# A change to a kernel

A Trainium2 kernel in raw Bass. Each change is traced through the code before it is run; then its result is given, and at the end why.

## The inputs

From the reference program:

~~~python
kernel_name = 'mk_sandwich_d1_jaxref_r8_9cdc19'
_drawn_inputs = setup_inputs
def setup_inputs(seed: int=0):
    np.random.seed(seed)
    _w = jnp.asarray
    def _L0_attn_setup():
        import jax, jax.numpy as jnp
        import numpy as np
        EPS = 1e-08
        def rms_norm(x, scale):
            d = x.shape[-1]
            norm = jnp.linalg.norm(x, ord=2, axis=-1, keepdims=True)
            rms = norm * d ** (-0.5)
            return scale * (x / (rms + EPS))
        key = jax.random.key(seed)
        ks = jax.random.split(key, 4)
        B, N, C, H = (2, 256, 128, 16)
        hd = C // H
        x = jax.random.normal(ks[0], (B, N, C), dtype=jnp.float32)
        Wqkv = jax.random.normal(ks[1], (C, 3 * C), dtype=jnp.float32) * C ** (-0.5)
        Wproj = jax.random.normal(ks[2], (C, C), dtype=jnp.float32) * C ** (-0.5)
        bproj = jnp.zeros((C,), dtype=jnp.float32)
        q_scale = jnp.ones((hd,), dtype=jnp.float32)
        k_scale = jnp.ones((hd,), dtype=jnp.float32)
        return {'x': x, 'Wqkv': Wqkv, 'Wproj': Wproj, 'bproj': bproj, 'q_scale': q_scale, 'k_scale': k_scale}
    _L0_attn_in = _L0_attn_setup()
    def _L0_ffn_setup():
        import jax, jax.numpy as jnp
        import numpy as np
        E, K = (8, 2)
        DM, DE = (128, 352)
        B, S = (1, 256)
        EPS = 1e-06
        def _rmsnorm(x, w):
            var = jnp.mean(jnp.square(x), axis=-1, keepdims=True)
            return x * jax.lax.rsqrt(var + EPS) * w
        key = jax.random.key(seed)
        kx, kg, k1, k2, k3 = jax.random.split(key, 5)
        def kaiming_uniform(k, shape, fan_in):
            bound = 1.0 / np.sqrt(fan_in)
            return jax.random.uniform(k, shape, jnp.float32, -bound, bound)
        return {'x': jax.random.normal(kx, (B, S, DM), jnp.float32), 'gate_w': kaiming_uniform(kg, (E, DM), DM), 'rms_w': jnp.ones((DM,), jnp.float32), 'W1': kaiming_uniform(k1, (E, DE, DM), DE * DM), 'W2': kaiming_uniform(k2, (E, DE, DM), DE * DM), 'W3': kaiming_uniform(k3, (E, DM, DE), DM * DE)}
    _L0_ffn_in = _L0_ffn_setup()
    _d = {'L0_attn_x': _L0_attn_in['x'], 'L0_attn_Wqkv': _L0_attn_in['Wqkv'], 'L0_attn_Wproj': _L0_attn_in['Wproj'], 'L0_attn_bproj': _L0_attn_in['bproj'], 'L0_attn_q_scale': _L0_attn_in['q_scale'], 'L0_attn_k_scale': _L0_attn_in['k_scale'], 'L0_ffn_gate_w': _L0_ffn_in['gate_w'], 'L0_ffn_rms_w': _L0_ffn_in['rms_w'], 'L0_ffn_W1': _L0_ffn_in['W1'], 'L0_ffn_W2': _L0_ffn_in['W2'], 'L0_ffn_W3': _L0_ffn_in['W3']}
    _x0 = _d['L0_attn_x']
    _d['L0_attn_x'] = jax.random.normal(jax.random.fold_in(jax.random.key(seed), 1), (4, 512, 128), dtype=_x0.dtype)
    del _x0
    return _d
def setup_inputs(seed=0):
    import zlib
    import numpy as np
    out = dict(_drawn_inputs(seed))
    spreads = {'L0_attn_bproj': (0.0, 0.1),
     'L0_attn_q_scale': (1.0, 0.2),
     'L0_attn_k_scale': (1.0, 0.2),
     'L0_ffn_rms_w': (1.0, 0.6)}
    factors = {'L0_ffn_gate_w': 47.621, 'L0_ffn_W1': 44.297, 'L0_ffn_W2': 43.579, 'L0_ffn_W3': 43.438}
    for name, (base, spread) in spreads.items():
        noise = np.random.default_rng([zlib.crc32(name.encode()), seed]).standard_normal(out[name].shape)
        drawn = base * np.exp(spread * noise) if base else spread * noise
        out[name] = jnp.asarray(drawn.astype(out[name].dtype))
    for name, factor in factors.items():
        out[name] = (out[name] * factor).astype(out[name].dtype)
    return out
~~~

## The kernel

This version passes the check below. Parts that the changes do not touch are left out, as marked.

~~~python
import concourse.bass as bass
from concourse import mybir
from contextlib import ExitStack
F32 = mybir.dt.float32
F16 = mybir.dt.float16
U32 = mybir.dt.uint32
ALU = mybir.AluOpType
ACT = mybir.ActivationFunctionType
AX = mybir.AxisListType
P = 128
B, N, C = 4, 512, 128
T = N // P
H, HD = 16, 8
G = H // 4
E, DE = 8, 352
PARTS = [(0, 128), (128, 128), (256, 96)]
TILES = E * len(PARTS)
UNITS = G * T
SLOTS = TILES
SAFE = 80.0
MAGIC = 0x5F3759DF
LN_EPS, QK_EPS, FFN_EPS = 1e-5, 1e-8, 1e-6
SPAN = 14
def slot_of(unit):
    return unit * SPAN // UNITS
UNITS_OF = [[u for u in range(UNITS) if slot_of(u) == s] for s in range(SLOTS)]
GROUP_END = {slot_of(T * (g + 1)): g for g in range(G)}
GROUP_NORM = {s + 1: g for s, g in GROUP_END.items()}
MISC = {0: ["logits"], 3: ["xT"], 4: ["qkv0"], 5: ["qkv1"], 6: ["qkv2"], 7: ["qkv3"],
        SPAN + 2: ["aT", "proj"], SPAN + 3: ["stack0"], SPAN + 4: ["stack1"], SPAN + 5: ["stack2"],
        SPAN + 6: ["stack3"], SPAN + 7: ["yT"]}
for s, g in GROUP_NORM.items():
    MISC[s] = [f"oT{g}"] + MISC.get(s, [])
PREP_LN, PREP_XN, PREP_SQUARES, PREP_GUESS, PREP_ROOT, PREP_INV, PREP_NORM, PREP_HIGH, PREP_LOW = (
    2, 3, 8, 9, 10, 13, 14, 14, 15)
POST_Z, POST_X1, POST_V, POST_Y = SPAN + 3, SPAN + 4, SPAN + 5, SPAN + 6
ROUTE, FINAL = 3, 1
CUT = 2
PREP_USES = ["xT", "qkv0", "qkv1", "qkv2", "qkv3", "stack0", "stack1", "stack2", "stack3"]
ALL_USES = [name for slot in sorted(MISC) for name in MISC[slot]]
POST_USES = [name for name in ALL_USES if name not in PREP_USES]
N_PREP, N_ALL = len(PREP_USES), len(ALL_USES)
assert ALL_USES[0] == "logits"
CREDIT = 3
def upto(n):
    return n + CREDIT
def spread(ap, axis, n):
    shape = list(ap.shape)
    shape[axis] = n
    return ap.broadcast_to(shape)
class Uses:
    def __init__(self, b, prep):
        self.b, self.alone = b, b is None
        self.base = 0 if b is None else b * N_ALL + N_PREP - 1
        self.names = PREP_USES if b is None else ALL_USES if prep else POST_USES
    def __getitem__(self, name):
        if isinstance(self.b, int) and self.b == B:
            return self.base - N_PREP + self.names.index(name)
        return self.base + self.names.index(name)
class Steps:
    def __init__(self, eng, sem, b, per):
        self.eng, self.sem, self.b, self.per, self.n = eng, sem, b, per, 0
    def do(self, instruction):
        self.n += 1
        assert self.n <= self.per
        instruction.then_inc(self.sem, 1)
    def wait(self):
        self.eng.wait_ge(self.sem, self.b * self.per + self.n)
def layers(nc, x, wqkv, wproj, bproj, q_scale, k_scale, gate_wT, rms_w, w1T, w2T, w3T, out):
    with ExitStack() as ctx:
        def sb(name, shape, dt=F32):
            return ctx.enter_context(nc.sbuf_tensor(name, shape, dt))
        def sem(name):
            return ctx.enter_context(nc.semaphore(name))
# ... lines 75 to 123 left out
        PR = 8
# ... lines 125 to 141 left out
        y_split = sb("y_split", [P, 2, T, C], F16)
        yT = sb("yT", [P, B, 2 * N], F16)
        logit = sb("logit", [P, T, E])
        top = sb("top", [P, T, E])
        top_at = sb("top_at", [P, T, E], U32)
# ... lines 147 to 157 left out
        HR = 3
# ... lines 159 to 162 left out
        f_var = sb("f_var", [P, T])
        f_rstd = sb("f_rstd", [P, T])
        fn = sb("fn", [P, T, C])
        result = sb("result", [P, T, C])
        bank = [ctx.enter_context(nc.psum_tensor(f"bank{i}", [P, N], F32)) for i in range(8)]
        o_bank, misc = bank[2], bank[7]
        def score_banks(ffn):
            return bank[0:2] if ffn is not None else bank[0:2] + bank[3:5]
        up_banks = bank[3:5]
        def gate_banks(att):
            return bank[5:6] if att is not None else [bank[5], bank[0]]
        def down_banks(att):
            return bank[6:7] if att is not None else [bank[6], bank[1]]
# ... lines 176 to 196 left out
        s_route, s_yv, s_yrstd, s_yhigh = sem("route_steps"), sem("yv_ready"), sem("y_rstd"), sem("y_high")
        s_fpool = sem("final_pool_steps")
        s_fin, s_fvar, s_frstd, s_result, s_out = (
            sem(n) for n in ("final_steps", "final_var", "final_rstd", "result_ready", "out_written"))
        block = ctx.enter_context(nc.Block())
        def misc_bank(name, att):
            if att is None and name not in ("xT", "logits"):
                return bank[int(name[-1]) + (4 if name.startswith("stack") else 0)]
            return misc
        def uses_of(att, prep, slots):
            return Uses(B, True) if att is None else Uses(att, prep is not None)
        def wanted(name, att, ffn, prep):
            stage = ffn if name == "logits" else prep if name in PREP_USES else att
            return stage is not None
        def tile_of(ap, b, t):
            if isinstance(b, int):
                return ap[:, b * T + t, :]
            return ap[:, bass.ds(b * T + t, 1), :].rearrange("p a c -> p (a c)")
# ... lines 215 to 218 left out
        def some(b):
            return not isinstance(b, int) or b > 0
        def iterations(start, run, eng):
            start()
            run(0, None, 1, None, range(SLOTS))
            run(1, 0, 2, None, range(CUT))
            with eng.Fori(1, B - 1) as b:
                run(b, b - 1, b + 1, None, range(CUT, SLOTS))
                run(b + 1, b, None, b - 1, range(CUT))
            run(B - 1, B - 2, None, None, range(CUT, SLOTS))
            run(None, B - 1, None, B - 2, range(SLOTS))
        @block.sync
        def _(sp):
            rows = x.rearrange("b (t p) c -> p (b t) c", p=P)
            sp.dma_start(stream[:, 0:T, :], rows[:, 0:T, :]).then_inc(s_x0, 16)
            sp.dma_start(wqkv_sb[:, :], wqkv).then_inc(s_wqkv, 16)
            sp.dma_start(qs_sb[:, :], q_scale).then_inc(s_small, 16)
            sp.dma_start(ks_sb[:, :], k_scale).then_inc(s_small, 16)
            sp.dma_start(stream[:, T:B * T, :], rows[:, T:B * T, :]).then_inc(s_x, 16)
            sp.dma_start(wproj_sb[:, :], wproj).then_inc(s_attn_w, 16)
            sp.dma_start(bproj_sb[:, :], bproj).then_inc(s_attn_w, 16)
            sp.dma_start(rms_sb[:, :], rms_w).then_inc(s_attn_w, 16)
            sp.dma_start(gw[:, :], gate_wT).then_inc(s_ffn_w, 16)
            sp.dma_start(w_raw[:, 0, :], w1T).then_inc(s_ffn_w, 16)
            sp.dma_start(w_raw[:, 1, :], w2T).then_inc(s_ffn_w, 16)
            for i, (first, rows_i) in enumerate(PARTS):
                sp.dma_start(w3[0:rows_i, :, i, :],
                             w3T[:, first:first + rows_i, :].rearrange("e p m -> p e m")).then_inc(s_w3, 16)
            def store(b):
                sp.wait_ge(s_result, upto(b + 1))
                dst = out[b] if isinstance(b, int) else out[bass.ds(b, 1)].rearrange("a n c -> (a n) c")
                sp.dma_start(dst.rearrange("(t p) c -> p t c", p=P), result[:, :, :]).then_inc(s_out, 16)
            def run(att, ffn, prep, end, slots):
                if end is not None:
                    store(end)
            iterations(lambda: None, run, sp)
            store(B - 1)
            sp.wait_ge(s_out, upto(16 * B))
        @block.gpsimd
        def _(pool):
# ... lines 259 to 272 left out
            pool.wait_ge(s_const, 5)
            def norm_power(b, ready, done, src, dst, n, of):
                pool.wait_ge(ready, b * of + n + 1)
                pool.tensor_tensor(dst[:, :], src[:, :], neg_half[:, :], ALU.pow).then_inc(done, 1)
            def prep_v(b, uses):
                if some(b):
                    pool.wait_ge(s_pv, b * UNITS)
                pool.wait_ge(s_free, uses["qkv3"] + 1)
                pool.tensor_tensor(held_pool[:, :], half[:, 0:1], half[:, 0:1], ALU.mult)
                for t in range(T):
                    ins = pool.tensor_copy(v_ext[:, t * H:(t + 1) * H, 0:HD],
                                           qkv[:, t, 2 * C:3 * C].rearrange("p (h c) -> p h c", c=HD))
                ins.then_inc(s_v, 1)
            def post(b):
                for n in range(2):
                    norm_power(b, s_pvar, s_prstd, p_var, p_rstd, n, 2)
                st = Steps(pool, s_ms, b, 4)
                pool.wait_ge(s_prstd, b * 2 + 2)
                st.do(pool.tensor_tensor(xin_ms[:, 0, :], p_rstd[:, :], p_rstd[:, :], ALU.mult))
                st.wait()
                st.do(pool.tensor_tensor(xin_ms[:, 1, :], xin_ms[:, 0, :], p_moments[:, :, 1], ALU.mult))
                st.wait()
                st.do(pool.tensor_tensor(xin_ms[:, 2, :], xin_ms[:, 1, :], ffn_eps[:, :], ALU.add))
                st.wait()
                st.do(pool.tensor_tensor(xin_ms[:, 3, :], xin_ms[:, 2, :], neg_half[:, :], ALU.pow))
                st.wait()
                pool.tensor_tensor(y_rstd[:, :], xin_ms[:, 3, :], p_rstd[:, :], ALU.mult).then_inc(s_yrstd, 1)
            def final(b):
                st = Steps(pool, s_fpool, b, T + 1)
                norm_power(b, s_fvar, s_frstd, f_var, f_rstd, 0, 1)
                pool.wait_ge(s_frstd, b + 1)
                pool.tensor_tensor(held_pool[:, :], half[:, 0:1], half[:, 0:1], ALU.mult)
                for t in range(T):
                    st.do(pool.tensor_scalar(fn[:, t, :], acc[:, t, :], f_moments[:, t, 0:1],
                                             f_rstd[:, t:t + 1], ALU.subtract, ALU.mult))
                pool.wait_ge(s_out, upto(16 * b))
                st.wait()
                st.do(pool.tensor_tensor(held_pool[:, :], half[:, 0:1], half[:, 0:1], ALU.mult))
                for t in range(T):
                    ins = pool.tensor_tensor(result[:, t, :], fn[:, t, :], tile_of(stream, b, t), ALU.add)
                ins.then_inc(s_result, 1)
            def start():
                norm_power(0, s_var, s_rstd, var_eps, rstd, 0, 1)
                prep_v(0, Uses(None, True))
            def run(att, ffn, prep, end, slots):
                if FINAL in slots and end is not None:
                    final(end)
                if PREP_LN in slots and prep is not None:
                    norm_power(prep, s_var, s_rstd, var_eps, rstd, 0, 1)
                    prep_v(prep, Uses(att, True))
                if POST_Z in slots and att is not None:
                    post(att)
            iterations(start, run, pool)
            final(B - 1)
        @block.tensor
        def _(pe):
            pe.wait_ge(s_ident, 1)
            pe.wait_ge(s_wqkv, 16)
            pe.wait_ge(s_ident16, 1)
            def fill(uses, name):
                n = uses[name]
                if uses.alone:
                    n = min(n, 1)
                if not isinstance(n, int) or n > 0:
                    pe.wait_ge(s_free, n)
            def transposes(dst, src, what):
                for t in range(T):
                    ins = pe.transpose(dst[:, t * P:(t + 1) * P], src(t), what[:, :])
                return ins
            def misc_use(name, uses, att, prep, y_ffn=None):
                misc = misc_bank(name, att)
                misc16 = misc[:, :].bitcast(F16)
                if name == "xT":
                    pe.wait_ge(s_xn, prep + 1)
                    fill(uses, name)
                    ins = transposes(misc, lambda t: xn[:, t, :], ident)
                elif name.startswith("qkv"):
                    t = int(name[3:])
                    fill(uses, name)
                    ins = pe.matmul(misc[:, 0:3 * C], xnT[:, t * P:(t + 1) * P], wqkv_sb[:, :],
                                    start=True, stop=True)
                elif name.startswith("stack"):
                    t = int(name[5:])
                    pe.wait_ge(s_stack, prep + 1)
                    fill(uses, name)
                    for qk in range(2):
                        for g in range(G):
                            at = (qk * G + g) * P
                            src = stack[:, qk, t * H + 4 * g:t * H + 4 * g + 4, :, :, :]
                            ins = pe.transpose(misc16[:, at:at + P],
                                               src.rearrange("p h a b c -> p (h a b c)"), ident16[:, :])
                elif name.startswith("oT"):
                    g = int(name[2:])
                    pe.wait_ge(s_o, att * G + g + 1)
                    fill(uses, name)
                    ins = transposes(misc, lambda t: oT[:, t * P:(t + 1) * P], ident)
                elif name == "aT":
                    fill(uses, name)
                    pe.wait_ge(s_free, uses["oT3"] + 1)
                    ins = transposes(misc, lambda t: attn[:, t, :], ident)
                elif name == "proj":
                    fill(uses, name)
                    pe.wait_ge(s_free, uses["aT"] + 1)
                    for t in range(T):
                        ins = pe.matmul(misc[:, t * C:(t + 1) * C], attnT[:, t * P:(t + 1) * P],
                                        wproj_sb[:, :], start=True, stop=True)
                elif name == "yT":
                    pe.wait_ge(s_y, att + 1)
                    fill(uses, name)
                    for s in range(2):
                        for t in range(T):
                            at = s * N + t * P
                            ins = pe.transpose(misc16[:, at:at + P], y_split[:, s, t, :], ident16[:, :])
                elif name == "logits":
                    fill(uses, name)
                    for t in range(T):
                        for i, (s, w) in enumerate(((0, gw_hi), (0, gw_lo), (1, gw_hi), (1, gw_lo))):
                            at = s * N + t * P
                            ins = pe.matmul(misc[:, t * E:(t + 1) * E], y_ffn[:, at:at + P], w[:, :],
                                            start=i == 0, stop=i == 3)
                ins.then_inc(s_full, 1)
            def scores(b, u, pair, banks):
                g, m = divmod(u, T)
                for j in (2 * pair, 2 * pair + 1):
                    n = 4 * u + j
                    if n >= len(banks):
                        pe.wait_ge(s_exp, b * 4 * UNITS + n - len(banks) + 1)
                    elif some(b):
                        pe.wait_ge(s_exp, b * 4 * UNITS)
                    r = slice(32 * j, 32 * j + 32)
                    pe.matmul(banks[n % len(banks)][:, :], qkT[r, G + g, m * P:(m + 1) * P], qkT[r, g, :],
                              start=True, stop=True).then_inc(s_qk, 1)
            def weighted(b, u):
                g, m = divmod(u, T)
                pe.wait_ge(s_exp, b * 4 * UNITS + 4 * u + 4)
                if u == 0:
                    pe.wait_ge(s_v, b + 1)
                if m == 0 and (g > 0 or some(b)):
                    pe.wait_ge(s_o, b * G + g)
                for j in range(4):
                    ins = pe.matmul(o_bank[32 * j:32 * j + 32, :], v_ext[:, m * H + 4 * g + j, :],
                                    probs[:, (4 * u + j) % PR, :], start=m == 0, stop=m == T - 1,
                                    skip_group_check=True)
                ins.then_inc(s_pv, 1)
            def expand(b, k, which, y_b, banks):
                e, i = divmod(k, len(PARTS))
                at, rows = e * DE + PARTS[i][0], PARTS[i][1]
                dst, done, used = banks[k % len(banks)], (s_up, s_gate)[which], (s_act, s_hid)[which]
                before = k + 1 - len(banks) if which == 0 else max(k + 1 - len(banks), 0)
                pe.wait_ge(used, upto(b * TILES + before))
                hi, lo = (w[:, which, at:at + rows] for w in (w_hi, w_lo))
                pe.matmul(dst[0:rows, :], hi, y_b[:, 0:N], start=True, stop=False)
                pe.matmul(dst[0:rows, :], hi, y_b[:, N:2 * N], start=False, stop=False)
                pe.matmul(dst[0:rows, :], lo, y_b[:, 0:N], start=False, stop=True).then_inc(done, 1)
            def contract(b, k, banks):
                e, i = divmod(k, len(PARTS))
                rows = PARTS[i][1]
                pe.wait_ge(s_hid, upto(b * TILES + k + 1))
                if i == 0:
                    pe.wait_ge(s_comb, upto(b * E + max(e + 1 - len(banks), 0)))
                for t in range(T):
                    ins = pe.matmul(banks[e % len(banks)][:, t * C:(t + 1) * C], hid[0:rows, k % HR, t * P:(t + 1) * P],
                                    w3[0:rows, e, i, :], start=i == 0 and t == 0,
                                    stop=i == len(PARTS) - 1, skip_group_check=True)
                ins.then_inc(s_dn, 1)
            def start():
                for name in PREP_USES:
                    misc_use(name, Uses(None, True), None, 0)
                pe.wait_ge(s_free, N_PREP)
            def run(att, ffn, prep, end, slots):
                uses = uses_of(att, prep, slots)
                s_banks, g_banks, d_banks = score_banks(ffn), gate_banks(att), down_banks(att)
                if ffn is not None:
                    y_ffn = batch_of(yT, ffn)
                    if 0 in slots:
                        pe.wait_ge(s_free, uses["logits"])
                else:
                    y_ffn = None
                if att is None:
                    pe.wait_ge(s_exp, B * 4 * UNITS)
                for s in slots:
                    units = UNITS_OF[s] if att is not None else []
                    if units:
                        scores(att, units[0], 0, s_banks)
                    if ffn is not None:
                        expand(ffn, s, 0, y_ffn, up_banks)
                        expand(ffn, s, 1, y_ffn, g_banks)
                    if units:
                        scores(att, units[0], 1, s_banks)
                        if units[0] > 0:
                            weighted(att, units[0] - 1)
                    if units[1:]:
                        scores(att, units[1], 0, s_banks)
                    if ffn is not None and s >= 1:
                        contract(ffn, s - 1, d_banks)
                    elif end is not None and s == 0:
                        contract(end, SLOTS - 1, down_banks(0))
                    if units[1:]:
                        scores(att, units[1], 1, s_banks)
                        weighted(att, units[0])
                    if att is not None and s == SPAN:
                        weighted(att, UNITS - 1)
                    if ffn is None and s == SPAN + 2:
                        pe.wait_ge(s_attn_w, 48)
                        pe.wait_ge(s_split, 4)
                        pe.wait_ge(s_w3, 48)
                    for name in MISC.get(s, ()):
                        if wanted(name, att, ffn, prep):
                            misc_use(name, uses, att, prep, y_ffn)
            iterations(start, run, pe)
            contract(B - 1, SLOTS - 1, down_banks(None))
        @block.scalar
        def _(act):
            act.wait_ge(s_const, 5)
            act.activation(warm[:, :], half[:, 0:1], ACT.Exp)
            act.wait_ge(s_c, 6)
            def copy_out(uses, name, dst, src):
                act.wait_ge(s_full, uses[name] + 1)
                act.activation(dst, src, ACT.Copy).then_inc(s_free, 1)
            def misc_use(name, uses, att, prep):
                misc = misc_bank(name, att)
                misc16 = misc[:, :].bitcast(F16)
                if name == "xT":
                    copy_out(uses, name, xnT[:, :], misc[:, :])
                elif name.startswith("qkv"):
                    if name == "qkv0" and some(prep):
                        act.wait_ge(s_v, prep)
                    t = int(name[3:])
                    copy_out(uses, name, qkv[:, t, :], misc[:, 0:3 * C])
                elif name.startswith("stack"):
                    t = int(name[5:])
                    copy_out(uses, name, qkT[:, :, t * P:(t + 1) * P],
                             misc16.rearrange("p (a n) -> p a n", n=P))
                elif name == "aT":
                    copy_out(uses, name, attnT[:, :], misc[:, :])
                elif name == "yT":
                    copy_out(uses, name, batch_of(yT, att), misc16)
            def high_parts(b):
                act.wait_ge(s_qkn, b + 1)
                for dst, src in ((stack[:, 0, :, 0, :, :], qn), (stack[:, 1, :, :, 0, :], kw)):
                    ins = act.activation(dst, spread(src[:, :, :].rearrange("p n (a c) -> p n a c", a=1), 2, 2),
                                         ACT.Copy)
                ins.then_inc(s_high, 1)
            def o_copy(b, g, uses):
                act.wait_ge(s_pv, b * UNITS + (g + 1) * T)
                if g > 0:
                    act.wait_ge(s_full, uses[f"oT{g - 1}"] + 1)
                act.activation(oT[:, :], o_bank[:, :], ACT.Copy).then_inc(s_o, 1)
            def exps(b, u, pair, banks):
                for j in (2 * pair, 2 * pair + 1):
                    n = 4 * u + j
                    act.wait_ge(s_qk, b * 4 * UNITS + n + 1)
                    if u >= 2:
                        act.wait_ge(s_pv, b * UNITS + u - 1)
                    elif some(b):
                        act.wait_ge(s_pv, b * UNITS)
                    act.activation(probs[:, n % PR, :], banks[n % len(banks)][:, :], ACT.Exp,
                                   bias=shift[:, :]).then_inc(s_exp, 1)
            def tanh(b, k):
                rows = PARTS[k % len(PARTS)][1]
                act.wait_ge(s_up, b * TILES + k + 1)
                act.wait_ge(s_act, upto(b * TILES + k - 1))
                act.activation(th[0:rows, k % 2, :], up_banks[k % 2][0:rows, :], ACT.Tanh, scale=0.5).then_inc(s_tanh, 1)
            def y_high(b):
                act.wait_ge(s_yrstd, b + 1)
                act.wait_ge(s_yv, b + 1)
                for t in range(T):
                    ins = act.activation(y_split[:, 0, t, :], yv[:, t, :], ACT.Copy, scale=y_rstd[:, t:t + 1])
                ins.then_inc(s_yhigh, 1)
            def start():
                for name in PREP_USES:
                    if name == "stack0":
                        high_parts(0)
                    misc_use(name, Uses(None, True), None, 0)
            def run(att, ffn, prep, end, slots):
                uses = uses_of(att, prep, slots)
                s_banks = score_banks(ffn)
                for s in slots:
                    units = UNITS_OF[s] if att is not None else []
                    if units:
                        exps(att, units[0], 0, s_banks)
                    if ffn is not None:
                        tanh(ffn, s)
                    for u in units:
                        if u > units[0]:
                            exps(att, u, 0, s_banks)
                        exps(att, u, 1, s_banks)
                    if prep is not None and s == PREP_HIGH:
                        high_parts(prep)
                    if att is not None and s in GROUP_END:
                        o_copy(att, GROUP_END[s], uses)
                    if att is not None and s == POST_Y:
                        y_high(att)
                    if ffn is not None and s == ROUTE:
                        act.wait_ge(s_gap, ffn + 1)
                        act.activation(e2[:, :], gap[:, :], ACT.Exp).then_inc(s_e2, 1)
                    for name in MISC.get(s, ()):
                        if wanted(name, att, ffn, prep):
                            misc_use(name, uses, att, prep)
            iterations(start, run, act)
        @block.vector
        def _(dve):
            v = dve
            for start in (s_act, s_hid, s_dn, s_comb, s_out, s_result):
                dve.sem_inc(start, CREDIT)
            c = Steps(dve, s_c, 0, 100)
            dve.wait_ge(s_small, 32)
            c.do(v.scalar_tensor_tensor(out=qks[:, :], in0=qs_sb[:, :], scalar=HD ** -0.5, in1=ks_sb[:, :],
# ... lines 581 to 603 left out
            def moments_of(st, src, s_mom, mom, var, ready):
                for t in range(T):
                    st.do(v.bn_stats(s_mom[:, t, :], src(t)))
                st.wait()
                st.do(v.tensor_copy(held_dve[:, :], half[:, 0:1]))
                for t in range(T):
                    st.do(v.bn_aggr(mom[:, t, :], s_mom[:, t, :]))
                st.wait()
                v.tensor_scalar(var[:, :], mom[:, :, 1], LN_EPS, None, ALU.add).then_inc(ready, 1)
# ... lines 613 to 616 left out
            def prep_ln(b):
                st = Steps(dve, s_prep, b, PREP_STEPS)
                dve.wait_ge(s_x if some(b) else s_x0, 16)
                moments_of(st, lambda t: tile_of(stream, b, t), stats, moments, var_eps, s_var)
                return st
            def prep_xn(b, st):
                dve.wait_ge(s_rstd, b + 1)
# ... lines 624 to 630 left out
            def prep_squares(b, st, uses):
                dve.wait_ge(s_free, uses["qkv3"] + 1)
                st.do(v.tensor_tensor(squares[:, :, :], qkv[:, :, 0:2 * C], qkv[:, :, 0:2 * C], ALU.mult))
                st.wait()
                st.do(v.reduce_sum(ssq[:, :], squares[:, :, :].rearrange("p t (h c) -> p (t h) c", c=HD), AX.X))
                st.wait()
            def prep_guess(b, st):
                st.do(v.tensor_scalar(msq[:, :], ssq[:, :], 1.0 / HD, None, ALU.mult))
                st.wait()
                st.do(v.tensor_scalar(guess[:, 0, :], msq[:, :].bitcast(U32), 1, 0xFFFFFFFF,
                                      ALU.logical_shift_right, ALU.bitwise_xor))
                st.wait()
                st.do(v.tensor_copy(held_dve[:, :], half[:, 0:1]))
                st.do(v.tensor_tensor(guess[:, 1, :], guess[:, 0, :], magic[:, :], ALU.add))
                st.wait()
            def prep_root(b, st, n):
                root = newton[:, 1 + n, :] if n else guess[:, 1, :].bitcast(F32)
                st.do(v.tensor_tensor(newton[:, 0, :], msq[:, :], root, ALU.mult))
                st.wait()
                st.do(v.scalar_tensor_tensor(out=newton[:, 1, :], in0=newton[:, 0, :], scalar=-0.5,
                                             in1=root, op0=ALU.mult, op1=ALU.mult))
                st.wait()
                st.do(v.scalar_tensor_tensor(out=newton[:, 2 + n, :], in0=newton[:, 1, :], scalar=1.5,
                                             in1=root, op0=ALU.add, op1=ALU.mult))
                st.wait()
            def prep_inv(b, st):
                st.do(v.tensor_tensor(rms[:, :], msq[:, :], newton[:, 4, :], ALU.mult))
                st.wait()
                st.do(v.tensor_scalar(rms_eps[:, :], rms[:, :], QK_EPS, None, ALU.add))
                st.wait()
                st.do(v.reciprocal(inv[:, :], rms_eps[:, :]))
                st.wait()
# ... lines 663 to 672 left out
            def prep_low(b, st):
                dve.wait_ge(s_high, b + 1)
                q2 = spread(qn[:, :, :].rearrange("p n (a c) -> p n a c", a=1), 2, 2)
                k2 = spread(kw[:, :, :].rearrange("p n (a c) -> p n a c", a=1), 2, 2)
                q_hi, q_lo = stack[:, 0, :, 0, :, :], stack[:, 0, :, 1, :, :]
                k_hi, k_lo = stack[:, 1, :, :, 0, :], stack[:, 1, :, :, 1, :]
                st.do(v.tensor_tensor(q_lo, q2, q_hi, ALU.subtract))
                v.tensor_tensor(k_lo, k2, k_hi, ALU.subtract).then_inc(s_stack, 1)
                assert st.n == PREP_STEPS, st.n
            PREP_STEPS = (2 * T + 1) + (T - 1) + 6 + (3 * 3 + 2 + 1 + 2) + 1
            def o_norm(b, g, uses):
                dve.wait_ge(s_full, uses[f"oT{g}"] + 1)
                view = misc[:, :].rearrange("p (t j c) -> p t j c", t=T, c=32)
                v.reciprocal(recip[:, :, :], view[:, :, :, HD]).then_inc(s_attn, 1)
                dve.wait_ge(s_attn, b * G + g + 1)
                v.tensor_tensor(attn[:, :, 32 * g:32 * g + 32].rearrange("p t (j c) -> p t j c", c=HD),
                                view[:, :, :, 0:HD],
                                spread(recip[:, :, :].rearrange("p t (j a) -> p t j a", a=1), 3, HD),
                                ALU.mult).then_inc(s_free, 1)
            POST_STEPS = 2 * (2 * T + 1) + 3 * T
            ROUTE_STEPS = 1 + T + 1 + T + 1 + 4 + 2 * T + 1
            def post_z(b, uses):
                st = Steps(dve, s_post, b, POST_STEPS)
                dve.wait_ge(s_full, uses["proj"] + 1)
                v.tensor_tensor(z[:, :, :], misc[:, :].rearrange("p (t c) -> p t c", t=T),
                                spread(bproj_sb[:, :].rearrange("p (a c) -> p a c", a=1), 1, T),
                                ALU.add).then_inc(s_free, 1)
                dve.wait_ge(s_free, uses["proj"] + 1)
                moments_of(st, lambda t: z[:, t, :], p_stats, p_moments, p_var, s_pvar)
                return st
            def post_x1(b, st):
                dve.wait_ge(s_prstd, 2 * b + 1)
                normalised(st, lambda t: zn[:, t, :], lambda t: z[:, t, :], p_moments, p_rstd)
                st.wait()
                for t in range(T):
                    st.do(v.tensor_tensor(x1[:, t, :], tile_of(stream, b, t), zn[:, t, :], ALU.add))
                st.wait()
                moments_of(st, lambda t: x1[:, t, :], p_stats, p_moments, p_var, s_pvar)
            def post_v(b, st):
                for t in range(T):
                    ins = v.scalar_tensor_tensor(out=yv[:, t, :], in0=x1[:, t, :],
                                                 scalar=p_moments[:, t, 0:1], in1=rms_sb[:, :],
                                                 op0=ALU.subtract, op1=ALU.mult)
                ins.then_inc(s_yv, 1)
                for t in range(T):
                    st.do(v.tensor_copy(tile_of(stream, b, t), x1[:, t, :]))
                assert st.n == POST_STEPS, st.n
            def post_y(b, st):
                dve.wait_ge(s_yhigh, b + 1)
                for t in range(T):
                    ins = v.scalar_tensor_tensor(out=y_split[:, 1, t, :], in0=yv[:, t, :],
                                                 scalar=y_rstd[:, t:t + 1], in1=y_split[:, 0, t, :],
                                                 op0=ALU.mult, op1=ALU.subtract)
                ins.then_inc(s_y, 1)
            def router(b, uses):
                st = Steps(dve, s_route, b, ROUTE_STEPS)
                dve.wait_ge(s_full, uses["logits"] + 1)
                v.tensor_copy(logit[:, :, :], misc[:, 0:T * E].rearrange("p (t e) -> p t e", t=T)
                              ).then_inc(s_free, 1)
                dve.wait_ge(s_free, uses["logits"] + 1)
                st.do(v.tensor_copy(held_dve[:, :], half[:, 0:1]))
                for t in range(T):
                    st.do(v.max(top[:, t, :], logit[:, t, :]))
                st.wait()
                v.tensor_tensor(gap[:, :], top[:, :, 1], top[:, :, 0], ALU.subtract).then_inc(s_gap, 1)
                st.do(v.tensor_copy(held_dve[:, :], half[:, 0:1]))
                for t in range(T):
                    st.do(v.max_index(top_at[:, t, :], top[:, t, :], logit[:, t, :]))
                st.wait()
                st.do(v.tensor_copy(top_no[:, :, :], top_at[:, :, 0:2]))
                for t in range(T):
                    v.tensor_scalar(xin[:, t, :], x1[:, t, :], p_moments[:, t, 0:1], p_rstd[:, t:t + 1],
                                    ALU.subtract, ALU.mult)
                dve.wait_ge(s_e2, b + 1)
                st.do(v.tensor_scalar(e_sum[:, :], e2[:, :], 1.0, None, ALU.add))
                st.wait()
                st.do(v.reciprocal(e_inv[:, :], e_sum[:, :]))
                st.wait()
                st.do(v.tensor_scalar(w_top[:, 0, :], e_inv[:, :], 0.5, None, ALU.mult))
                st.wait()
                st.do(v.tensor_tensor(w_top[:, 1, :], w_top[:, 0, :], e2[:, :], ALU.mult))
                st.wait()
                for n, dst in enumerate((w_a, w_b)):
                    for t in range(T):
                        st.do(v.tensor_scalar(dst[:, t, :], expert_no[:, :], top_no[:, t, n:n + 1],
                                              w_top[:, n, t:t + 1], ALU.is_equal, ALU.mult))
                st.wait()
                st.do(v.tensor_tensor(route[:, :], w_a[:, :, :].rearrange("p t e -> p (t e)"),
                                      w_b[:, :, :].rearrange("p t e -> p (t e)"), ALU.add))
                assert st.n == ROUTE_STEPS, st.n
            def hidden(b, k, banks):
                rows = PARTS[k % len(PARTS)][1]
# ... lines 765 to 774 left out
            def combine(b, e, banks):
                dve.wait_ge(s_dn, upto(b * TILES + (e + 1) * len(PARTS)))
                if e == 0:
                    dve.wait_ge(s_route, (b + 1) * ROUTE_STEPS)
                    dve.wait_ge(s_result, upto(b))
                else:
                    dve.wait_ge(s_comb, upto(b * E + e))
                for t in range(T):
                    before = xin if e == 0 else acc
                    ins = v.scalar_tensor_tensor(out=acc[:, t, :],
                                                 in0=banks[e % len(banks)][:, t * C:(t + 1) * C],
                                                 scalar=route[:, t * E + e:t * E + e + 1],
                                                 in1=before[:, t, :], op0=ALU.mult, op1=ALU.add)
                ins.then_inc(s_comb, 1)
            FIN_STEPS = 2 * T + 1
            def final(b):
                dve.wait_ge(s_comb, upto((b + 1) * E))
                dve.wait_ge(s_result, upto(b))
                st = Steps(dve, s_fin, b, FIN_STEPS)
                moments_of(st, lambda t: acc[:, t, :], f_stats, f_moments, f_var, s_fvar)
                assert st.n == FIN_STEPS
            def start():
                st = prep_ln(0)
                prep_xn(0, st)
                prep_squares(0, st, Uses(None, True))
                prep_guess(0, st)
                for n in range(3):
                    prep_root(0, st, n)
                prep_inv(0, st)
                prep_norm(0, st)
                prep_low(0, st)
            st_prep = st_post = None
            def run(att, ffn, prep, end, slots):
                nonlocal st_prep, st_post
                uses = uses_of(att, prep, slots)
                g_banks, d_banks = gate_banks(att), down_banks(att)
                for s in slots:
                    if end is not None and s == FINAL:
                        combine(end, E - 1, down_banks(0))
                        final(end)
                    if ffn is not None and s == ROUTE:
                        router(ffn, uses)
                    if ffn is not None and s >= 4 and (s - 4) % len(PARTS) == 0:
                        combine(ffn, (s - 4) // len(PARTS), d_banks)
                    if ffn is not None:
                        hidden(ffn, s, g_banks)
                    elif s in (3, 6):
                        split_weights((s - 3) // 3)
                    if att is not None and s in GROUP_NORM:
                        o_norm(att, GROUP_NORM[s], uses)
                    if prep is not None:
                        if s == PREP_LN:
                            st_prep = prep_ln(prep)
                        elif s == PREP_XN:
                            prep_xn(prep, st_prep)
                        elif s == PREP_SQUARES:
                            prep_squares(prep, st_prep, uses)
                        elif s == PREP_GUESS:
                            prep_guess(prep, st_prep)
                        elif PREP_ROOT <= s < PREP_ROOT + 3:
                            prep_root(prep, st_prep, s - PREP_ROOT)
                        elif s == PREP_INV:
                            prep_inv(prep, st_prep)
                        elif s == PREP_NORM:
                            prep_norm(prep, st_prep)
                        elif s == PREP_LOW:
                            prep_low(prep, st_prep)
                    if att is not None:
                        if s == POST_Z:
                            st_post = post_z(att, uses)
                        elif s == POST_X1:
                            post_x1(att, st_post)
                        elif s == POST_V:
                            post_v(att, st_post)
                        elif s == POST_Y:
                            post_y(att, st_post)
            iterations(start, run, dve)
            combine(B - 1, E - 1, down_banks(None))
            final(B - 1)
def kernel(L0_attn_x, L0_attn_Wqkv, L0_attn_Wproj, L0_attn_bproj, L0_attn_q_scale, L0_attn_k_scale,
           L0_ffn_gate_w, L0_ffn_rms_w, L0_ffn_W1, L0_ffn_W2, L0_ffn_W3):
    import numpy as np
    import concourse.bacc as bacc
    from concourse.bass_utils import run_bass_kernel_spmd
    def rows(a, repeat=1):
        return np.ascontiguousarray(np.broadcast_to(np.tile(np.asarray(a), repeat), (P, a.shape[0] * repeat)))
# ... lines 861 to 874 left out
    args = [nc.dram_tensor(f"in_{name}", a.shape, mybir.dt.from_np(a.dtype), kind="ExternalInput").ap()
            for name, a in arrays.items()]
    out = nc.dram_tensor("out_dram", (B, N, C), F32, kind="ExternalOutput").ap()
    layers(nc, *args, out)
    r = run_bass_kernel_spmd(nc, [{f"in_{name}": a for name, a in arrays.items()}], core_ids=[0])
    return r.results[0]["out_dram"]
~~~

## The check

Each version is built for the chip and then run in the instruction-level simulator with its race detector on. The run must end, and the outputs must be finite and agree with the reference within bounds. A version can fail by a data race, a semaphore race, a deadlock, NaN or inf, wrong values, a read of memory that it has not written, or a refusal by the build. The simulator fills memory that was never written with NaN and refuses most reads of bytes that still belong to an earlier tile.

## Change 1, to the kernel above

~~~diff
--- before.py
+++ after.py
@@ -26,15 +26,15 @@
 UNITS_OF = [[u for u in range(UNITS) if slot_of(u) == s] for s in range(SLOTS)]
 GROUP_END = {slot_of(T * (g + 1)): g for g in range(G)}
 GROUP_NORM = {s + 1: g for s, g in GROUP_END.items()}
-MISC = {0: ["logits"], 3: ["xT"], 4: ["qkv0"], 5: ["qkv1"], 6: ["qkv2"], 7: ["qkv3"],
-        SPAN + 2: ["aT", "proj"], SPAN + 3: ["stack0"], SPAN + 4: ["stack1"], SPAN + 5: ["stack2"],
-        SPAN + 6: ["stack3"], SPAN + 7: ["yT"]}
+MISC = {0: ["logits"], 5: ["xT"], 6: ["qkv0", "qkv1"], 7: ["qkv2", "qkv3"],
+        SPAN: ["stack0"], SPAN + 2: ["aT", "stack1"], SPAN + 3: ["proj"], SPAN + 4: ["stack2"],
+        SPAN + 5: ["stack3"], SPAN + 8: ["yT"]}
 for s, g in GROUP_NORM.items():
     MISC[s] = [f"oT{g}"] + MISC.get(s, [])
-PREP_LN, PREP_XN, PREP_SQUARES, PREP_GUESS, PREP_ROOT, PREP_INV, PREP_NORM, PREP_HIGH, PREP_LOW = (
-    2, 3, 8, 9, 10, 13, 14, 14, 15)
-POST_Z, POST_X1, POST_V, POST_Y = SPAN + 3, SPAN + 4, SPAN + 5, SPAN + 6
-ROUTE, FINAL = 3, 1
+PREP_LN, PREP_XN, PREP_SQUARES, PREP_GUESS, PREP_ROOT, PREP_INV, PREP_NORM, PREP_LOW = (
+    2, 4, 8, 9, 10, 11, 12, 13)
+POST_Z, POST_X1, POST_MOMENTS, POST_V, POST_Y, POST_STREAM = (SPAN + n for n in (3, 4, 5, 6, 7, 8))
+FINAL, TOP2, ROUTE = 1, 1, 3
 CUT = 2
 PREP_USES = ["xT", "qkv0", "qkv1", "qkv2", "qkv3", "stack0", "stack1", "stack2", "stack3"]
 ALL_USES = [name for slot in sorted(MISC) for name in MISC[slot]]
@@ -58,8 +58,8 @@
             return self.base - N_PREP + self.names.index(name)
         return self.base + self.names.index(name)
 class Steps:
-    def __init__(self, eng, sem, b, per):
-        self.eng, self.sem, self.b, self.per, self.n = eng, sem, b, per, 0
+    def __init__(self, eng, sem, b, per, done=0):
+        self.eng, self.sem, self.b, self.per, self.n = eng, sem, b, per, done
     def do(self, instruction):
         self.n += 1
         assert self.n <= self.per
@@ -299,7 +299,6 @@
                 pool.tensor_tensor(y_rstd[:, :], xin_ms[:, 3, :], p_rstd[:, :], ALU.mult).then_inc(s_yrstd, 1)
             def final(b):
                 st = Steps(pool, s_fpool, b, T + 1)
-                norm_power(b, s_fvar, s_frstd, f_var, f_rstd, 0, 1)
                 pool.wait_ge(s_frstd, b + 1)
                 pool.tensor_tensor(held_pool[:, :], half[:, 0:1], half[:, 0:1], ALU.mult)
                 for t in range(T):
@@ -316,6 +315,7 @@
                 prep_v(0, Uses(None, True))
             def run(att, ffn, prep, end, slots):
                 if FINAL in slots and end is not None:
+                    norm_power(end, s_fvar, s_frstd, f_var, f_rstd, 0, 1)
                     final(end)
                 if PREP_LN in slots and prep is not None:
                     norm_power(prep, s_var, s_rstd, var_eps, rstd, 0, 1)
@@ -323,6 +323,7 @@
                 if POST_Z in slots and att is not None:
                     post(att)
             iterations(start, run, pool)
+            norm_power(B - 1, s_fvar, s_frstd, f_var, f_rstd, 0, 1)
             final(B - 1)
         @block.tensor
         def _(pe):
@@ -452,10 +453,14 @@
                     pe.wait_ge(s_exp, B * 4 * UNITS)
                 for s in slots:
                     units = UNITS_OF[s] if att is not None else []
+                    names = [n for n in MISC.get(s, ()) if wanted(n, att, ffn, prep)]
                     if units:
                         scores(att, units[0], 0, s_banks)
                     if ffn is not None:
                         expand(ffn, s, 0, y_ffn, up_banks)
+                    for name in names[:-1]:
+                        misc_use(name, uses, att, prep, y_ffn)
+                    if ffn is not None:
                         expand(ffn, s, 1, y_ffn, g_banks)
                     if units:
                         scores(att, units[0], 1, s_banks)
@@ -472,13 +477,12 @@
                         weighted(att, units[0])
                     if att is not None and s == SPAN:
                         weighted(att, UNITS - 1)
-                    if ffn is None and s == SPAN + 2:
+                    if ffn is None and s == SPAN + 1:
                         pe.wait_ge(s_attn_w, 48)
                         pe.wait_ge(s_split, 4)
                         pe.wait_ge(s_w3, 48)
-                    for name in MISC.get(s, ()):
-                        if wanted(name, att, ffn, prep):
-                            misc_use(name, uses, att, prep, y_ffn)
+                    for name in names[-1:]:
+                        misc_use(name, uses, att, prep, y_ffn)
             iterations(start, run, pe)
             contract(B - 1, SLOTS - 1, down_banks(None))
         @block.scalar
@@ -553,22 +557,25 @@
                         exps(att, units[0], 0, s_banks)
                     if ffn is not None:
                         tanh(ffn, s)
-                    for u in units:
-                        if u > units[0]:
-                            exps(att, u, 0, s_banks)
-                        exps(att, u, 1, s_banks)
-                    if prep is not None and s == PREP_HIGH:
-                        high_parts(prep)
+                    names = [n for n in MISC.get(s, ()) if wanted(n, att, ffn, prep)]
+                    for name in names[:-1]:
+                        misc_use(name, uses, att, prep)
+                    if units:
+                        exps(att, units[0], 1, s_banks)
                     if att is not None and s in GROUP_END:
                         o_copy(att, GROUP_END[s], uses)
+                    for u in units[1:]:
+                        exps(att, u, 0, s_banks)
+                        exps(att, u, 1, s_banks)
+                    if prep is not None and s == PREP_LOW:
+                        high_parts(prep)
                     if att is not None and s == POST_Y:
                         y_high(att)
-                    if ffn is not None and s == ROUTE:
+                    if ffn is not None and s == TOP2 + 1:
                         act.wait_ge(s_gap, ffn + 1)
                         act.activation(e2[:, :], gap[:, :], ACT.Exp).then_inc(s_e2, 1)
-                    for name in MISC.get(s, ()):
-                        if wanted(name, att, ffn, prep):
-                            misc_use(name, uses, att, prep)
+                    for name in names[-1:]:
+                        misc_use(name, uses, att, prep)
             iterations(start, run, act)
         @block.vector
         def _(dve):
@@ -690,7 +697,8 @@
                                 spread(recip[:, :, :].rearrange("p t (j a) -> p t j a", a=1), 3, HD),
                                 ALU.mult).then_inc(s_free, 1)
             POST_STEPS = 2 * (2 * T + 1) + 3 * T
-            ROUTE_STEPS = 1 + T + 1 + T + 1 + 4 + 2 * T + 1
+            TOP2_STEPS = 1 + T
+            ROUTE_STEPS = TOP2_STEPS + 1 + T + 1 + 4 + 2 * T + 1
             def post_z(b, uses):
                 st = Steps(dve, s_post, b, POST_STEPS)
                 dve.wait_ge(s_full, uses["proj"] + 1)
@@ -706,6 +714,7 @@
                 st.wait()
                 for t in range(T):
                     st.do(v.tensor_tensor(x1[:, t, :], tile_of(stream, b, t), zn[:, t, :], ALU.add))
+            def post_moments(b, st):
                 st.wait()
                 moments_of(st, lambda t: x1[:, t, :], p_stats, p_moments, p_var, s_pvar)
             def post_v(b, st):
@@ -714,6 +723,7 @@
                                                  scalar=p_moments[:, t, 0:1], in1=rms_sb[:, :],
                                                  op0=ALU.subtract, op1=ALU.mult)
                 ins.then_inc(s_yv, 1)
+            def post_stream(b, st):
                 for t in range(T):
                     st.do(v.tensor_copy(tile_of(stream, b, t), x1[:, t, :]))
                 assert st.n == POST_STEPS, st.n
@@ -724,7 +734,7 @@
                                                  scalar=y_rstd[:, t:t + 1], in1=y_split[:, 0, t, :],
                                                  op0=ALU.mult, op1=ALU.subtract)
                 ins.then_inc(s_y, 1)
-            def router(b, uses):
+            def top_2(b, uses):
                 st = Steps(dve, s_route, b, ROUTE_STEPS)
                 dve.wait_ge(s_full, uses["logits"] + 1)
                 v.tensor_copy(logit[:, :, :], misc[:, 0:T * E].rearrange("p (t e) -> p t e", t=T)
@@ -735,6 +745,9 @@
                     st.do(v.max(top[:, t, :], logit[:, t, :]))
                 st.wait()
                 v.tensor_tensor(gap[:, :], top[:, :, 1], top[:, :, 0], ALU.subtract).then_inc(s_gap, 1)
+                assert st.n == TOP2_STEPS
+            def router(b):
+                st = Steps(dve, s_route, b, ROUTE_STEPS, TOP2_STEPS)
                 st.do(v.tensor_copy(held_dve[:, :], half[:, 0:1]))
                 for t in range(T):
                     st.do(v.max_index(top_at[:, t, :], top[:, t, :], logit[:, t, :]))
@@ -812,8 +825,10 @@
                     if end is not None and s == FINAL:
                         combine(end, E - 1, down_banks(0))
                         final(end)
+                    if ffn is not None and s == TOP2:
+                        top_2(ffn, uses)
                     if ffn is not None and s == ROUTE:
-                        router(ffn, uses)
+                        router(ffn)
                     if ffn is not None and s >= 4 and (s - 4) % len(PARTS) == 0:
                         combine(ffn, (s - 4) // len(PARTS), d_banks)
                     if ffn is not None:
@@ -831,8 +846,10 @@
                             prep_squares(prep, st_prep, uses)
                         elif s == PREP_GUESS:
                             prep_guess(prep, st_prep)
-                        elif PREP_ROOT <= s < PREP_ROOT + 3:
-                            prep_root(prep, st_prep, s - PREP_ROOT)
+                            prep_root(prep, st_prep, 0)
+                        elif s == PREP_ROOT:
+                            prep_root(prep, st_prep, 1)
+                            prep_root(prep, st_prep, 2)
                         elif s == PREP_INV:
                             prep_inv(prep, st_prep)
                         elif s == PREP_NORM:
@@ -844,10 +861,14 @@
                             st_post = post_z(att, uses)
                         elif s == POST_X1:
                             post_x1(att, st_post)
+                        elif s == POST_MOMENTS:
+                            post_moments(att, st_post)
                         elif s == POST_V:
                             post_v(att, st_post)
                         elif s == POST_Y:
                             post_y(att, st_post)
+                        elif s == POST_STREAM:
+                            post_stream(att, st_post)
             iterations(start, run, dve)
             combine(B - 1, E - 1, down_banks(None))
             final(B - 1)
~~~

### Trace

1. Hunks in order.
   - Tables: `MISC`, `PREP_*` and `POST_*` slots move. `PREP_HIGH` goes; `TOP2`, `POST_MOMENTS` and `POST_STREAM` arrive.
   - `Steps` gains `done`.
   - Pool: `norm_power` for `f_rstd` is lifted out of `final` to both callers.
   - PE: all but the last misc use of a slot run between the two `expand` calls (bank 7, `s_full`, `s_free`). The weight waits move to `SPAN + 1`.
   - ACT: the same split. `o_copy` moves before later units, `high_parts` to `PREP_LOW`, `e2` to slot 2.
   - DVE: the router splits into `top_2` (slot 1) and `router` (slot 3). `post_moments` and `post_stream` are cut out; roots are regrouped.

2. Use numbering. `slot_of` gives slot 0 units 0,1 and slot 7 units 8,9; the other slots up to 13 hold one unit each. `GROUP_END` = {3:0, 7:1, 10:2, 14:3}; `GROUP_NORM` = {4, 8, 11, 15}. `ALL_USES` becomes logits 0, oT0 1, xT 2, qkv0..3 3-6, oT1 7, oT2 8, stack0 9, oT3 10, aT 11, stack1 12, proj 13, stack2 14, stack3 15, yT 16, so N_ALL is 17 and N_PREP 9. Does the base still match the real count? Batch 0 starts at s_free 9 and has 16 uses: 25 = 1*17+8. Batch 3 starts at 59 = 3*17+8, with 8 uses, giving 67. `Uses(4)` gives 76-9+0 = 67. It matches.

3. Are issue order and index order equal on PE and ACT? Both compute `names` alike, run `names[:-1]` mid-slot and `names[-1:]` last. Slot 6 is qkv0, qkv1; slot 7 qkv2, qkv3; slot 16 aT, stack1. With prep None, slot 16 is just aT, taken last on both. `PREP_USES` order is kept, and `start` does not use the slots. Every `fill` waits for all earlier uses to be freed, so bank 7 never has a PE write beside an ACT or DVE read.

4. Mid-slot cycles. Slot 6: PE issues scores(6,0), up(6), then qkv0, which waits for s_free of xT. ACT copies xT at the end of slot 5, before anything of slot 6. ACT then does exps(6,0), tanh(6), qkv0; its `s_v` wait concerns the preceding prep and is already met. Gate(6) needs hidden(5) only. Slot 7: qkv2 needs qkv1, which ACT copies at the end of slot 6. No cycle.

5. Slot 16: aT needs `uses["oT3"] + 1`, hence `o_norm(3)` in DVE slot 15, behind hidden(15), whose tanh and gate were issued in slot 15. oT3 needs stack0 freed, at the end of ACT slot 14, and `s_o`, from `o_copy` earlier in that slot. On PE `weighted(att, UNITS - 1)` precedes stack0. All of these point backwards.

6. `o_copy` earlier, slot 7: it waits s_pv for 8 units. PE runs scores(8,1), then `weighted(att, units[0] - 1)`, unit 7, before unit 9. scores(9,0) needs s_exp 35 and 36, given by exps(8,1), which ACT issued before `o_copy`. weighted(8) waits s_o = 2 and scores(9,1) waits exps(9,0), after `o_copy` on ACT. Slots 3 and 10 hold one unit and give the same picture. For `g > 0` the oT overwrite is closed by `act.wait_ge(s_full, uses[f"oT{g - 1}"] + 1)`.

7. Does stack0 at slot 14 overwrite `qkT` while the current batch still reads it? The last reader is scores(15,1) in slot 13. ACT has waited s_qk up to 64 in exps(15,1) before slot 14, and every later stack copy follows. This closes.

8. Prep chain. prep_xn in slot 4 precedes xT in slot 5, which waits `s_xn`. Squares in slot 8 wait for qkv3. Guess plus root 0 run in slot 9, roots 1 and 2 in 10, inv 11, norm 12, low 13: the same order and step count, with each root ending in `st.wait()`. high_parts in ACT slot 13 waits `s_qkn` from DVE slot 12; prep_low waits `s_high`. ACT before it needs scores(15,1) behind gate(13), which needs hidden(12), issued before prep_norm. The `stack` buffer was released when ACT waited for the prior stack3's `s_full`. The bodies of prep_xn, prep_norm and hidden are partly unseen.

9. Router split. `top_2` ends at n = 5, asserted. `router` starts from 5 and adds 1+4+1+4+8+1 = 19, reaching 24 = ROUTE_STEPS. top_2(b) runs in `run(b + 1, b, ...)` slot 1, router for it in the next trip as `b - 1`; the wait values agree. Could combine(end, 7) lose `route`? That runs in slot 1, before router rewrites `route` in slot 3. `top` and `logit` are read by the earlier router under `st.wait()` before the new top_2 writes them. For max_index, top_2 has waited on the max steps.

10. `e2` in ACT slot 2 waits s_gap from DVE slot 1. top_2 waits logits at the end of PE slot 0, which depends on ACT slot 0 and hidden(end, 23), both earlier. Router in slot 3 waits s_e2. For the last run, ffn = 3 and logits = 67 hold too. Rewriting `gap` follows the earlier s_e2 wait.

11. Post chain. Steps are 9 in post_z, the normalised and x1 steps, 9 moments, then 4 stream copies: unchanged order, total 30. The `st.wait()` on x1 now opens post_moments. Pool's `post` waits s_pvar 2b+1, then 2b+2. y_high in slot 21 waits s_yv (slot 20) and s_yrstd. yT in slot 22 waits s_y from DVE slot 21.

12. Is the late `stream` write, slot 22, ordered before Pool's `final`? Pool reads that tile after `s_fvar`, raised by DVE's final(b) many slots later. The Trainium skill's tensor engine page calls the VectorE queue strict FIFO, and ordered steps with waits lie between. x1 is next rewritten at slot 18 of the following batch, on DVE. router's own x1 read needs no move.

13. Moved weight waits: slot 15 with ffn None precedes aT (16) and proj (17), so `wproj_sb` is ready, and `bproj_sb` reaches DVE through proj's `s_full`. split_weights runs in DVE slots 3 and 6, before slot 15. Pool's `norm_power` keeps its position before each `final`, with s_fvar values unchanged.

14. New names: `POST_STREAM` is 22, below 24 slots. No remaining printed line uses `PREP_HIGH`. No operand or buffer shape changes.

15. Nothing found breaks order, count or progress. The riskiest new access is the stack0 copy into `qkT` at slot 14, closed by the s_qk waits in exps(15,1). The forecast is a pass, with some doubt left to the unseen lines.

Verdict before the run: it passes the check (chance of passing: 88 in 100).

### Result

The version passed the check.

## Why change 1 passed

A near version failed with a data race:

~~~text
RaceCondition: Single-core race (core 0)
READ(top_at) without proper synchronization with prior op WRITE(top_at) which is DVE instruction #367, but this READ is only synchronized with DVE instructions through #364.
Prior Instruction I-4107 : DVE MaxIndex out=[dt.uint32@top_at_set:[[32, 128], [1, 8]]] in=[dt.float32@top_set:[[32, 128], [1, 8]], dt.float32@logit_set:[[32, 128], [1, 8]]]  update:S[route_steps]++1
Current Instruction I-4112 : DVE TensorCopy wait:S[route_steps]>=10 out=[dt.float32@top_no_set:[[8, 128], [1, 8]]] in=[dt.uint32@top_at_set:[[32, 128], [8, 4], [1, 2]]]  update:S[route_steps]++1
~~~

From that version to this one:

~~~diff
--- before.py
+++ after.py
@@ -59,6 +59,6 @@
         return self.base + self.names.index(name)
 class Steps:
-    def __init__(self, eng, sem, b, per):
-        self.eng, self.sem, self.b, self.per, self.n = eng, sem, b, per, 0
+    def __init__(self, eng, sem, b, per, done=0):
+        self.eng, self.sem, self.b, self.per, self.n = eng, sem, b, per, done
     def do(self, instruction):
         self.n += 1
@@ -698,5 +698,6 @@
                                 ALU.mult).then_inc(s_free, 1)
             POST_STEPS = 2 * (2 * T + 1) + 3 * T
-            ROUTE_STEPS = 1 + T + 1 + T + 1 + 4 + 2 * T + 1
+            TOP2_STEPS = 1 + T
+            ROUTE_STEPS = TOP2_STEPS + 1 + T + 1 + 4 + 2 * T + 1
             def post_z(b, uses):
                 st = Steps(dve, s_post, b, POST_STEPS)
@@ -745,6 +746,7 @@
                 st.wait()
                 v.tensor_tensor(gap[:, :], top[:, :, 1], top[:, :, 0], ALU.subtract).then_inc(s_gap, 1)
-                return st
-            def router(b, st):
+                assert st.n == TOP2_STEPS
+            def router(b):
+                st = Steps(dve, s_route, b, ROUTE_STEPS, TOP2_STEPS)
                 st.do(v.tensor_copy(held_dve[:, :], half[:, 0:1]))
                 for t in range(T):
@@ -815,7 +817,7 @@
                 prep_norm(0, st)
                 prep_low(0, st)
-            st_prep = st_post = st_route = None
+            st_prep = st_post = None
             def run(att, ffn, prep, end, slots):
-                nonlocal st_prep, st_post, st_route
+                nonlocal st_prep, st_post
                 uses = uses_of(att, prep, slots)
                 g_banks, d_banks = gate_banks(att), down_banks(att)
@@ -825,7 +827,7 @@
                         final(end)
                     if ffn is not None and s == TOP2:
-                        st_route = top_2(ffn, uses)
+                        top_2(ffn, uses)
                     if ffn is not None and s == ROUTE:
-                        router(ffn, st_route)
+                        router(ffn)
                     if ffn is not None and s >= 4 and (s - 4) % len(PARTS) == 0:
                         combine(ffn, (s - 4) // len(PARTS), d_banks)
~~~

The easiest place to break was the split of the router across `CUT`. `top_2` runs in slot 1, inside `range(CUT)`; `router` runs in slot 3, inside `range(CUT, SLOTS)`. In the `Fori` body the second range is emitted first, so the Python code for `router` of batch `b - 1` is built before `top_2` of batch `b`.

The near version passed the `Steps` object through `st_route`. When the body was built, that object came from `run(1, 0, 2, None, range(CUT))`, so its `b` was the constant 0. One held step and four `max_index` steps after `TOP2_STEPS` give 5 + 1 + 4 = 10, which is the message's `wait:S[route_steps]>=10`. On the second trip batch 1 needs 24 + 10 = 34, so the value 10 is already met and nothing orders the `TensorCopy` behind `MaxIndex`.

The passing version builds a fresh object from its own argument, `st = Steps(dve, s_route, b, ROUTE_STEPS, TOP2_STEPS)`, so the threshold is `b * 24 + 10` on every trip. The deciding rule comes from the code (`self.b * self.per + self.n`) and the message. `st_prep` and `st_post` are safe because all their slots lie at or after `CUT`.

On a chip. No chip run of this version is shown, and a pass in the simulator leaves that open.

The trace in hindsight. The forecast was right. Step 9 decided it: it recounted 5 and 19 to 24 and placed `top_2` and `router` in different trips with agreeing wait values. It did not name the emission order that makes the fresh `Steps` necessary.

Step 3 is false in "Every `fill` waits for all earlier uses to be freed": when `uses.alone` holds, `n = min(n, 1)`, so in `start` it waits for at most one. Bank 7 still holds there, since only xT uses it before stack3, and that one wait covers xT.

Step 4 writes `scores(6,0)` and `exps(6,0)` for slot 6, but by the table of step 2 that slot holds unit 7, and unit 6 lies in slot 5; the order it argues from is unaffected.

The other numbers recount correctly. Step 8 rested partly on left-out lines, as it said; step 11 on `normalised` without saying so. The pass settles both doubts for the simulator only.

To carry over. When a step counter is split over two parts of a loop body that is emitted in rotated order, check which batch value the Python object held when each wait was built, and evaluate the threshold on the second trip.
